# A change to a kernel

A Trainium2 kernel in raw Bass. Each change is traced through the code before it is run; then its result is given, and at the end why.

## The inputs

From the reference program:

~~~python
kernel_name = 'mk_flamingo_gated_d1_seqx_r8_3b58e6'
~~~

The reference program's inputs, by name, type and shape:

~~~text
x: float32 [8, 128, 512]
ctx_4096: float32 [8, 128, 512]
mask_BxSxS2_bk0: bool [8, 128, 128]
g_xattn: float32 [1]
g_ffn: float32 [1]
L0_xattn_position_bias: float32 [32, 128, 128]
L0_xattn_ln_weight: float32 [512]
L0_xattn_w_q: float32 [4096, 512]
L0_xattn_w_k: float32 [4096, 512]
L0_xattn_w_v: float32 [4096, 512]
L0_xattn_w_out: float32 [512, 4096]
L0_ffn_base_W: float32 [512, 512]
L0_ffn_gate_W: float32 [28, 512]
L0_ffn_lora_A: float32 [28, 8, 512]
L0_ffn_lora_B: float32 [28, 512, 8]
~~~

## The kernel

This version passes the check below. Parts that the changes do not touch are left out, as marked.

~~~python
from contextlib import ExitStack
import concourse.bass as bass
from concourse import mybir
F32 = mybir.dt.float32
F32R = mybir.dt.float32r
U8 = mybir.dt.uint8
U32 = mybir.dt.uint32
ALU = mybir.AluOpType
ACT = mybir.ActivationFunctionType
AX = mybir.AxisListType
P = 128
B, S, D = 8, 128, 512
H, DH = 32, 128
# ... lines 14 to 17 left out
T = B * S
C = D // P
HP = 2
NPH = H // HP
HALF = T // 2
UNITS = HP * 2
BU = B // 2
QK = 2 * UNITS
VC = B // 2
PROJ = QK + VC
BANKS = 4
WQ, WK, WV, WO = range(4)
WN = C * HP * DH
ER = E * R
ERH = ER // 2
G = B // 2
LG = 256
def build(nc, x, ctx_t, weights, bias, mask, g_x, g_f, ln_w, out):
    ctx = ExitStack()
    with ctx:
        def sb(name, shape, dt=F32):
            return ctx.enter_context(nc.sbuf_tensor(name, shape, dt))
        def sem(name):
            return ctx.enter_context(nc.semaphore(name))
        def bank(name):
            return ctx.enter_context(nc.psum_tensor(name, [P, 512], F32))
        xt_hi, xt_lo = sb("xt_hi", [P, C, T], F32R), sb("xt_lo", [P, C, T], F32R)
        ct_hi, ct_lo = sb("ct_hi", [P, C, T], F32R), sb("ct_lo", [P, C, T], F32R)
        w_hi, w_lo = sb("w_hi", [P, 4, WN], F32R), sb("w_lo", [P, 4, WN], F32R)
        w_raw = sb("w_raw", [P, 4, WN])
        qt, kt = sb("qt", [P, HP, T]), sb("kt", [P, HP, T])
        v_sb = sb("v_sb", [P, B, HP * DH])
        at_hi, at_lo = sb("at_hi", [P, HP, T], F32R), sb("at_lo", [P, HP, T], F32R)
# ... lines 51 to 59 left out
        ident = sb("ident", [P, P])
        lnw = sb("lnw", [P, D])
        gates = sb("gates", [P, 2])
# ... lines 63 to 76 left out
        score_ps = [bank(f"score_ps{i}") for i in range(2)]
        turn_ps, pv_ps = bank("turn_ps"), bank("pv_ps")
        proj_ps = [bank(f"proj_ps{i}") for i in range(BANKS)]
        ctx_raw = [t[:, i, :] for t in (qt, kt) for i in range(HP)]
        xn = comb[:, :, :, :].rearrange("p h (a b) s -> p (h a) (b s)", b=D // S)
        xf = v_sb[:, :, :].rearrange("p (i n) d -> p i (n d)", n=2)
        result = probs[:, :, :, :].rearrange("p n b s -> p n (b s)")
        x_again = [w_raw[:, i // 2, (i % 2) * D:(i % 2 + 1) * D] for i in range(6)] + [qt[:, 0, i * D:(i + 1) * D] for i in range(2)]
# ... lines 85 to 96 stand in the diff
        w_hi_done = [sem(f"w_hi_done{k}") for k in range(4)]
        w_lo_done = [sem(f"w_lo_done{k}") for k in range(4)]
        ctx_hi_done, ctx_lo_done = sem("ctx_hi_done"), sem("ctx_lo_done")
        ident_zero, ident_done, pow_const, ids_done = sem("ident_zero"), sem("ident_done"), sem("pow_const"), sem("ids_done")
        dve_step = sem("dve_step")
        var_done, rstd0_done = sem("var_done"), sem("rstd0_done")
        xn_done, xt_turned = sem("xn_done"), sem("xt_turned")
        xt_hi_done, xt_lo_done = sem("xt_hi_done"), sem("xt_lo_done")
        acc_done = sem("acc_done")
        mask_done, comb_done, tanh_done = sem("mask_done"), sem("comb_done"), sem("tanh_done")
        proj_done, proj_copied = sem("proj_done"), sem("proj_copied")
        scores_done, biased, max_done = sem("scores_done"), sem("biased"), sem("max_done")
# ... lines 109 to 115 stand in the diff
        hg_done, hg_turned, hg_hi_done, hg_lo_done = sem("hg_done"), sem("hg_turned"), sem("hg_hi_done"), sem("hg_lo_done")
        ffn_done, final_done = sem("ffn_done"), sem("final_done")
        block = ctx.enter_context(nc.Block())
        @block.sync
        def _(sp):
            def load_w(k, p):
                sp.dma_start(w_raw[:, k, :], weights[p, k] if isinstance(p, int)
# ... lines 123 to 136 stand in the diff
            load_w(WO, 0)
            def refill(p):
                for k in (WQ, WK, WV):
                    sp.wait_ge(w_lo_done[k], p + 1)
                    load_w(k, p + 1)
            def refill_out(p):
                sp.wait_ge(w_lo_done[WO], p + 1)
                load_w(WO, p + 1)
            with sp.Fori(0, NPH - 1) as p:
                refill(p)
# ... lines 147 to 157 stand in the diff
            for i in range(B):
                sp.wait_ge(final_done, i + 1)
                sp.dma_start(out[i], result[:, i % UNITS, :]).then_inc(stored[i % UNITS], 16)
            for s in stored:
                sp.wait_ge(s, 16 * (B // UNITS))
        @block.gpsimd
        def _(pool):
            pool.memset(ident[:, :], 0.0).then_inc(ident_zero, 1)
            pool.wait_ge(ident_zero, 1)
            pool.affine_select(out=ident[:, :], in_=ident[:, :], compare_op=ALU.not_equal, fill=1.0, base=0,
                               pattern=[[-1, P]], channel_multiplier=1).then_inc(ident_done, 1)
# ... lines 169 to 182 stand in the diff
            def inverse_root(n, v, r):
                pool.wait_ge(var_done, n)
# ... lines 185 to 187 left out
            for g in range(2):
                at = slice(g * G, (g + 1) * G)
                inverse_root(2 * g + 1, var_e[:, at], rstd[:, at])
# ... lines 191 to 206 stand in the diff
                if g == 0:
# ... lines 208 to 219 stand in the diff
            def q_or_k(m):
                u, t = m // 2, (qt, kt)[m % 2]
                return t[:, u % HP, (u // HP) * HALF:(u // HP + 1) * HALF]
            def v_dst(m):
                return v_sb[:, 2 * m:2 * m + 2, :].rearrange("p b d -> p (b d)")
            def exps(a, u):
                act.wait_ge(max_done, a * UNITS + (u + 1))
                for i in range(BU):
# ... lines 228 to 261 stand in the diff
                a = p - 1
                def chunk(n):
                    copy_proj(p, n, n % BANKS, q_or_k(n) if n < QK else v_dst(n - QK))
# ... lines 265 to 273 left out
                lead_at(a, 1)
                for n in (4, 5, 6):
                    chunk(n)
# ... lines 277 to 297 stand in the diff
                    act.wait_ge(xf_turned, i - G + 1)
                act.activation(xf[:, i % G, :], acc[:, i, :], ACT.Identity, bias=shift[:, i:i + 1],
                               scale=rstd[:, i:i + 1]).then_inc(xf_done, 1)
            def lead_xf(i):
                act.wait_ge(xf_turned, i + 1)
                act.activation(xt_hi[:, :, i * P:(i + 1) * P], score_ps[i % 2][:, :].rearrange("p (c s) -> p c s", c=C),
                               ACT.Copy).then_inc(xf_hi_done, 1)
            def exp_gap(g):
                act.wait_ge(gap_done, g + 1)
                act.activation(e_gap[:, g * G:(g + 1) * G], gap[:, g * G:(g + 1) * G], ACT.Exp).then_inc(e_gap_done, 1)
            def lead_hg(n):
                act.wait_ge(hg_turned, n + 1)
                if n:
                    act.wait_ge(ffn_done, 2 * n)
# ... lines 312 to 321 stand in the diff
                lead_xf(i)
            exp_gap(0)
            lead_hg(0)
            exp_gap(1)
            for n in range(1, B // 2):
                lead_hg(n)
        @block.vector
        def _(dve):
            steps = [0]
            def ordered(ins):
                steps[0] += 1
                ins.then_inc(dve_step, 1)
                dve.wait_ge(dve_step, steps[0])
            def refine(n, r, v, t):
                dve.wait_ge(rstd0_done, n)
                ordered(dve.tensor_tensor(t, r, r, ALU.mult))
                ordered(dve.scalar_tensor_tensor(out=t, in0=t, scalar=-0.5, in1=v, op0=ALU.mult, op1=ALU.mult))
                ordered(dve.scalar_tensor_tensor(out=r, in0=t, scalar=1.5, in1=r, op0=ALU.add, op1=ALU.mult))
            def variances(i0):
# ... lines 341 to 386 stand in the diff
                dve.wait_ge(scores_done, a * UNITS + (u + 1))
                dve.wait_ge(comb_done, a * HP + (j + 1))
                dve.tensor_tensor(probs[:, u, :, :], score_ps[u % 2][:, :].rearrange("p (b s) -> p b s", b=BU),
                                  comb[:, j, t * BU:(t + 1) * BU, :], ALU.add).then_inc(biased, 1)
                dve.wait_ge(biased, a * UNITS + (u + 1))
                dve.tensor_reduce(neg_max[:, u, :], probs[:, u, :, :], AX.X, ALU.max, negate=True).then_inc(max_done, 1)
            def normalise(a, u):
                t = u // HP
                dve.wait_ge(exp_done, a * UNITS + (u + 1))
                dve.reciprocal(row_scale[:, u, :], row_sum[:, u, :]).then_inc(scaled, 1)
                dve.wait_ge(scaled, a * (2 * UNITS) + (2 * u + 1))
                dve.tensor_tensor(row_scale[:, u, :], row_scale[:, u, :], row_any[:, t * BU:(t + 1) * BU],
                                  ALU.mult).then_inc(scaled, 1)
                dve.wait_ge(scaled, a * (2 * UNITS) + (2 * u + 2))
                dve.tensor_tensor(probs[:, u, :, :], probs[:, u, :, :],
                                  row_scale[:, u, :].unsqueeze(2).to_broadcast([P, BU, S]), ALU.mult).then_inc(probs_done, 1)
# ... lines 403 to 413 stand in the diff
            def iteration(a):
                add_bias(a, 0)
                add_bias(a, 1)
# ... lines 417 to 424 left out
                rest_at(a, 1)
                normalise(a, 3)
                copy_turned(a, 2)
# ... lines 428 to 451 stand in the diff
                refine(5 + g, rstd[:, at], var_e[:, at], newton[:, at])
                dve.scalar_tensor_tensor(out=shift[:, at], in0=mean_var[:, at, 0], scalar=-1.0, in1=rstd[:, at],
                                         op0=ALU.mult, op1=ALU.mult).then_inc(shift_done, 1)
            def best(g):
# ... lines 456 to 459 left out
                at = slice(g * G, (g + 1) * G)
# ... lines 461 to 465 left out
            def gate(g):
                at = slice(g * G, (g + 1) * G)
# ... lines 468 to 483 left out
            def rest_hg(n):
                dve.wait_ge(hg_hi_done, n + 1)
                dve.tensor_tensor(hgt_lo[:, :, :, :], hgt_ps, hgt_hi[:, :, :, :].bitcast(F32),
                                  ALU.subtract).then_inc(hg_lo_done, 1)
            def finish(i):
                dve.wait_ge(ffn_done, i + 1)
                if i >= UNITS:
# ... lines 491 to 542 stand in the diff
            finish(1)
            rest_hg(1)
            gate(1)
            finish(2)
            finish(3)
            for n in (2, 3):
                rest_hg(n)
                finish(2 * n)
# ... lines 551 to 578 stand in the diff
                    pe.wait_ge(biased, a * UNITS + (u - 1))
                for i in range(BU):
                    b = t * BU + i
                    mm = pe.matmul(score_ps[u % 2][:, i * S:(i + 1) * S], qt[:, j, b * S:(b + 1) * S], kt[:, j, b * S:(b + 1) * S],
                                   start=True, stop=True)
                mm.then_inc(scores_done, 1)
            def turn(a, u):
                pe.wait_ge(probs_done, a * UNITS + (u + 1))
                for i in range(BU):
                    mm = pe.transpose(turn_ps[:, i * S:(i + 1) * S], probs[:, u, i, :], ident[:, :])
                mm.then_inc(turned, 1)
            def pv(a, u):
                j, t = u % HP, u // HP
                pe.wait_ge(turn_copied, a * UNITS + (u + 1))
                if u:
                    pe.wait_ge(at_split, a * UNITS + u)
                for i in range(BU):
                    b = t * BU + i
# ... lines 597 to 638 stand in the diff
                    if n < BANKS:
                        pe.wait_ge(acc_done, (p - 1) * B + (B - BANKS + n + 1))
                    else:
                        pe.wait_ge(proj_copied, p * PROJ + (n - BANKS + 1))
                    if n == 0:
                        pe.wait_ge(w_lo_done[WQ], p + 1)
                    if n == 1:
                        pe.wait_ge(w_lo_done[WK], p + 1)
# ... lines 647 to 657 stand in the diff
                pv(a, 0)
                turn(a, 1)
                scores(a, 3)
                chunk(4)
                pv(a, 1)
                chunk(5)
                turn(a, 2)
                chunk(6)
                pv(a, 2)
# ... lines 667 to 698 stand in the diff
                    pe.wait_ge(xf_lo_done, i - 1)
                for c in range(C):
                    mm = pe.transpose(score_ps[i % 2][:, c * P:(c + 1) * P], xf[:, i % G, c * P:(c + 1) * P], ident[:, :])
                mm.then_inc(xf_turned, 1)
            def rows(i):
                return lambda s, c: xt2[s][:, c, i * P:(i + 1) * P]
            def logits(i):
# ... lines 706 to 717 stand in the diff
                    for m, (l, r) in enumerate(((0, 0), (1, 0), (0, 1))):
                        pe.matmul(o, rows(i)(l, c), base_w[r][:, c, :], start=(c == 0 and m == 0), stop=False)
            def turn_hg(n):
# ... lines 721 to 723 left out
                for i in range(2):
                    for e in range(2):
                        mm = pe.transpose(hgt_ps[:, i, e, :], hg[:, (2 * n + i) % G, e * ERH:(e + 1) * ERH], ident[:, :])
                mm.then_inc(hg_turned, 1)
            def lora(i):
                pe.wait_ge(hg_lo_done, i // 2 + 1)
                o = proj_ps[i % 3][:, :]
                for e in range(2):
# ... lines 732 to 748 stand in the diff
            lora(0)
            lora(1)
# ... lines 751 to 764 left out
def kernel(**inputs):
# ... lines 766 to 771 left out
    weights = np.zeros((NPH + 1, 4, P, WN), np.float32)
# ... lines 773 to 775 left out
    base = a["L0_ffn_base_W"].T.reshape(C, P, D).transpose(1, 0, 2).reshape(P, 2, WN)
# ... lines 777 to 780 left out
    weights[NPH, 2] = lg.reshape(C, P, LG).transpose(1, 0, 2).reshape(P, WN)
# ... lines 782 to 797 left out
~~~

## The check

Each version is built for the chip and then run in the instruction-level simulator with its race detector on. The run must end, and the outputs must be finite and agree with the reference within bounds. A version can fail by a data race, a semaphore race, a deadlock, NaN or inf, wrong values, a read of memory that it has not written, or a refusal by the build. The simulator fills memory that was never written with NaN and refuses most reads of bytes that still belong to an earlier tile.

## Change 1, to the kernel above

~~~diff
--- before.py
+++ after.py
@@ -85,12 +85,19 @@
         base_w = [w[:, 0:2, :].rearrange("p a (c n) -> p (a c) n", n=D) for w in (w_hi, w_lo)]
         lg_w = [w[:, 2, :].rearrange("p (c n) -> p c n", n=LG) for w in (w_hi, w_lo)]
         lb_w = [w[0:ERH, 3, :].rearrange("p (e n) -> p e n", n=D) for w in (w_hi, w_lo)]
+        xn_ps = [score_ps[0], score_ps[1], turn_ps, pv_ps]
+        at_last = (ct_hi, ct_lo)
+        wo_last = (ct_hi[:, HP, :], ct_lo[:, HP, :])
+        LAST = NPH - 1
+        def half(t):
+            return slice(t * HALF, (t + 1) * HALF)
         def lg_ps(i):
             return (turn_ps, pv_ps)[i % G // 2][:, (i % 2) * LG:(i % 2 + 1) * LG]
         hgt_ps = proj_ps[3][0:ERH, :].rearrange("p (i e s) -> p i e s", i=2, e=2)
         x_in = [sem(f"x_in{i}") for i in range(4)]
-        ctx_in = [sem(f"ctx_in{i}") for i in range(C)]
+        ctx_in = [[sem(f"ctx_in{c}_{t}") for c in range(C)] for t in range(2)]
         w_in = [sem(f"w_in{k}") for k in range(4)]
+        wk_half_in, wk_half_hi, wk_half_lo = sem("wk_half_in"), sem("wk_half_hi"), sem("wk_half_lo")
         bias_in, mask_in, small_in = sem("bias_in"), sem("mask_in"), sem("small_in")
         x2_in = [sem(f"x2_in{i}") for i in range(B)]
         stored = [sem(f"stored{i}") for i in range(UNITS)]
@@ -109,7 +116,7 @@
         exp_done, scaled, probs_done = sem("exp_done"), sem("scaled"), sem("probs_done")
         turned, turn_copied = sem("turned"), sem("turn_copied")
         pv_done, at_hi_done, at_split = sem("pv_done"), sem("at_hi_done"), sem("at_split")
-        out_done = sem("out_done")
+        out_done, first_share = sem("out_done"), sem("first_share")
         resid_done, shift_done = sem("resid_done"), sem("shift_done")
         xf_done, xf_turned, xf_hi_done, xf_lo_done = sem("xf_done"), sem("xf_turned"), sem("xf_hi_done"), sem("xf_lo_done")
         logits_done, gap_done, e_gap_done = sem("logits_done"), sem("gap_done"), sem("e_gap_done")
@@ -123,14 +130,24 @@
                              else weights[bass.ds(p, 1), k].rearrange("a p n -> p (a n)")).then_inc(w_in[k], 16)
             def load_x(i):
                 sp.dma_start(acc[:, 2 * i:2 * i + 2, :], x[2 * i:2 * i + 2].rearrange("b s d -> s b d")).then_inc(x_in[i], 16)
-            load_w(WK, 0)
+            def load_ctx(c, t):
+                sp.dma_start(ctx_raw[c][:, half(t)], ctx_t[c][:, half(t)]).then_inc(ctx_in[t][c], 16)
+            sp.dma_start(w_raw[:, WK, 0:WN // 2], weights[0, WK][:, 0:WN // 2]).then_inc(wk_half_in, 16)
+            load_ctx(0, 0)
+            load_ctx(1, 0)
+            sp.dma_start(w_raw[:, WK, WN // 2:WN], weights[0, WK][:, WN // 2:WN]).then_inc(w_in[WK], 16)
+            load_ctx(2, 0)
+            load_ctx(3, 0)
             for c in range(C):
-                sp.dma_start(ctx_raw[c], ctx_t[c]).then_inc(ctx_in[c], 16)
+                load_ctx(c, 1)
             load_x(0)
             load_x(1)
             load_w(WV, 0)
             load_x(2)
             load_x(3)
+            sp.dma_start(lnw[:, :], ln_w.rearrange("(a n) -> a n", a=1).to_broadcast([P, D])).then_inc(small_in, 16)
+            sp.dma_start(gates[:, 0:1], g_x.rearrange("(a n) -> a n", a=1).to_broadcast([P, 1])).then_inc(small_in, 16)
+            sp.dma_start(gates[:, 1:2], g_f.rearrange("(a n) -> a n", a=1).to_broadcast([P, 1])).then_inc(small_in, 16)
             load_w(WQ, 0)
             sp.dma_start(mask_u8[:, :, :], mask.rearrange("b q k -> q b k")).then_inc(mask_in, 16)
             sp.dma_start(bias_sb[:, :, :], bias[0]).then_inc(bias_in, 16)
@@ -147,11 +164,15 @@
                 sp.wait_ge(comb_done, p * HP + HP)
                 sp.dma_start(bias_sb[:, :, :], bias[bass.ds(p + 1, 1)].rearrange("a q h k -> q (a h) k")).then_inc(bias_in, 16)
                 refill_out(p)
-            refill(NPH - 1)
-            refill_out(NPH - 1)
-            for i in range(6):
+            refill(LAST)
+            def load_x_again(i):
                 sp.wait_ge(w_lo_done[i // 2], NPH + 1)
                 sp.dma_start(x_again[i], x[i]).then_inc(x2_in[i], 16)
+            for i in range(G):
+                load_x_again(i)
+            refill_out(LAST)
+            for i in range(G, 6):
+                load_x_again(i)
             sp.wait_ge(scores_done, UNITS * NPH)
             for i in range(6, B):
                 sp.dma_start(x_again[i], x[i]).then_inc(x2_in[i], 16)
@@ -169,14 +190,16 @@
             pool.memset(pow_half[:, :], -0.5).then_inc(pow_const, 1)
             pool.iota(expert_id[:, :], pattern=[[1, E]], base=0, channel_multiplier=0,
                       allow_small_or_imprecise_dtypes=True).then_inc(ids_done, 1)
-            def rest(k, p):
+            def rest(k, p, hi=None, lo=None):
+                hi, lo = (w_hi[:, k, :], w_lo[:, k, :]) if hi is None else (hi, lo)
                 pool.wait_ge(w_hi_done[k], p + 1)
-                pool.tensor_tensor(w_lo[:, k, :], w_raw[:, k, :], w_hi[:, k, :].bitcast(F32),
-                                   ALU.subtract).then_inc(w_lo_done[k], 1)
+                pool.tensor_tensor(lo, w_raw[:, k, :], hi.bitcast(F32), ALU.subtract).then_inc(w_lo_done[k], 1)
             def add_mask(p, first):
                 pool.wait_ge(bias_in, (p + 1) * 16)
                 for j in range(HP):
-                    if not first:
+                    if first:
+                        pool.wait_ge(xt_turned, G + (j + 1) * (G // HP))
+                    else:
                         pool.wait_ge(biased, (p - 1) * UNITS + (HP + j + 1))
                     pool.tensor_tensor(comb[:, j, :, :], mask_add[:, :, :],
                                        bias_sb[:, j:j + 1, :].to_broadcast([P, B, S]), ALU.add).then_inc(comb_done, 1)
@@ -191,16 +214,20 @@
                 inverse_root(2 * g + 2, var_e[:, at], rms[:, at])
             rest(WQ, 0)
             pool.wait_ge(mask_done, 1)
-            pool.wait_ge(xt_turned, B)
             add_mask(0, True)
             for k in (WQ, WK, WV):
                 rest(k, 1)
             rest(WO, 0)
-            with pool.Fori(1, NPH) as p:
+            with pool.Fori(1, LAST) as p:
                 add_mask(p, False)
                 for k in (WQ, WK, WV):
                     rest(k, p + 1)
                 rest(WO, p)
+            add_mask(LAST, False)
+            rest(WQ, NPH)
+            rest(WK, NPH)
+            rest(WO, LAST, *wo_last)
+            rest(WV, NPH)
             for g in range(2):
                 at = slice(g * G, (g + 1) * G)
                 inverse_root(5 + g, var_e[:, at], rstd[:, at])
@@ -208,12 +235,9 @@
                     rest(WO, NPH)
         @block.scalar
         def _(act):
-            act.dma_start(lnw[:, :], ln_w.rearrange("(a n) -> a n", a=1).to_broadcast([P, D])).then_inc(small_in, 16)
-            act.dma_start(gates[:, 0:1], g_x.rearrange("(a n) -> a n", a=1).to_broadcast([P, 1])).then_inc(small_in, 16)
-            act.dma_start(gates[:, 1:2], g_f.rearrange("(a n) -> a n", a=1).to_broadcast([P, 1])).then_inc(small_in, 16)
-            def lead(k, p):
+            def lead(k, p, hi=None):
                 act.wait_ge(w_in[k], (p + 1) * 16)
-                act.activation(w_hi[:, k, :], w_raw[:, k, :], ACT.Copy).then_inc(w_hi_done[k], 1)
+                act.activation(w_hi[:, k, :] if hi is None else hi, w_raw[:, k, :], ACT.Copy).then_inc(w_hi_done[k], 1)
             def copy_proj(p, n, i, dst):
                 act.wait_ge(proj_done, p * PROJ + (n + 1))
                 act.activation(dst, proj_ps[i][:, :], ACT.Copy).then_inc(proj_copied, 1)
@@ -228,34 +252,50 @@
                     e = act.activation(probs[:, u, i, :], probs[:, u, i, :], ACT.Exp,
                                        bias=neg_max[:, u, i:i + 1], accum_out=row_sum[:, u, i:i + 1])
                 e.then_inc(exp_done, 1)
-            def lead_at(a, u):
+            def lead_at(a, u, hi=at_hi):
                 act.wait_ge(pv_done, a * UNITS + (u + 1))
-                act.activation(at_hi[:, u % HP, (u // HP) * HALF:(u // HP + 1) * HALF], pv_ps[:, :],
-                               ACT.Copy).then_inc(at_hi_done, 1)
+                act.activation(hi[:, u % HP, half(u // HP)], pv_ps[:, :], ACT.Copy).then_inc(at_hi_done, 1)
             def lead_xt(i):
                 act.wait_ge(xt_turned, i + 1)
-                act.activation(xt_hi[:, :, i * P:(i + 1) * P], score_ps[i % 2][:, :].rearrange("p (c s) -> p c s", c=C),
+                act.activation(xt_hi[:, :, i * P:(i + 1) * P], xn_ps[i % G][:, :].rearrange("p (c s) -> p c s", c=C),
                                ACT.Copy).then_inc(xt_hi_done, 1)
             act.wait_ge(pow_const, 1)
             act.activation(warm[:, :], pow_half[:, 0:1], ACT.Exp)
-            lead(WK, 0)
+            def lead_ctx(c, t):
+                act.wait_ge(ctx_in[t][c], 16)
+                act.activation(ct_hi[:, c, half(t)], ctx_raw[c][:, half(t)], ACT.Copy).then_inc(ctx_hi_done, 1)
+            act.wait_ge(wk_half_in, 16)
+            act.activation(w_hi[:, WK, 0:WN // 2], w_raw[:, WK, 0:WN // 2], ACT.Copy).then_inc(wk_half_hi, 1)
+            lead_ctx(0, 0)
+            lead_ctx(1, 0)
+            act.wait_ge(w_in[WK], 16)
+            act.activation(w_hi[:, WK, WN // 2:WN], w_raw[:, WK, WN // 2:WN], ACT.Copy).then_inc(w_hi_done[WK], 1)
+            lead_ctx(2, 0)
+            lead_ctx(3, 0)
             for c in range(C):
-                act.wait_ge(ctx_in[c], 16)
-                act.activation(ct_hi[:, c, :], ctx_raw[c], ACT.Copy).then_inc(ctx_hi_done, 1)
+                lead_ctx(c, 1)
+            for m in range(UNITS - 1):
+                copy_proj(0, m, m % BANKS, q_or_k(2 * m + 1))
             lead(WV, 0)
-            for m in range(UNITS):
-                copy_proj(0, m, m % BANKS, q_or_k(2 * m + 1))
-            lead(WQ, 0)
+            copy_proj(0, UNITS - 1, UNITS - 1, q_or_k(2 * UNITS - 1))
+            for m in range(2):
+                copy_proj(0, UNITS + m, m, v_dst(m))
             act.wait_ge(small_in, 48)
             act.activation(tanh_g[:, :], gates[:, :], ACT.Tanh).then_inc(tanh_done, 1)
-            for g in range(2):
-                for m in range(g * VC // 2, (g + 1) * VC // 2):
-                    copy_proj(0, UNITS + m, m % BANKS, v_dst(m))
-                for i in range(g * G, (g + 1) * G):
-                    lead_xt(i)
-            for m in range(UNITS):
-                copy_proj(0, UNITS + VC + m, m % BANKS, q_or_k(2 * m))
-            for k in (WQ, WK, WV):
+            lead(WQ, 0)
+            lead_xt(0)
+            lead_xt(1)
+            copy_proj(0, UNITS + 2, 2, v_dst(2))
+            lead_xt(2)
+            lead_xt(3)
+            copy_proj(0, UNITS + 3, 0, q_or_k(0))
+            for i in range(G, B):
+                lead_xt(i)
+            for m in range(1, UNITS):
+                copy_proj(0, UNITS + 3 + m, m % 3, q_or_k(2 * m))
+            lead(WQ, 1)
+            copy_proj(0, PROJ - 1, 3, v_dst(3))
+            for k in (WK, WV):
                 lead(k, 1)
             lead(WO, 0)
             def iteration(p):
@@ -277,21 +317,35 @@
                 lead_at(a, 2)
                 chunk(7)
                 lead_at(a, 3)
+                if isinstance(p, int):
+                    return
                 for n in range(QK, PROJ):
                     chunk(n)
                 for k in (WQ, WK, WV):
                     lead(k, p + 1)
                 act.wait_ge(out_done, p * B)
                 lead(WO, p)
-            with act.Fori(1, NPH) as p:
+            with act.Fori(1, LAST) as p:
                 iteration(p)
-            exps(NPH - 1, 0)
-            exps(NPH - 1, 1)
-            exps(NPH - 1, 2)
-            lead_at(NPH - 1, 0)
-            exps(NPH - 1, 3)
-            for u in (1, 2, 3):
-                lead_at(NPH - 1, u)
+            iteration(LAST)
+            def last_v(m):
+                copy_proj(LAST, QK + m, m, v_dst(m))
+            lead(WQ, NPH)
+            lead(WK, NPH)
+            last_v(0)
+            exps(LAST, 0)
+            last_v(1)
+            last_v(2)
+            exps(LAST, 1)
+            last_v(3)
+            lead(WO, LAST, wo_last[0])
+            lead_at(LAST, 0, at_last[0])
+            exps(LAST, 2)
+            lead(WV, NPH)
+            lead_at(LAST, 1, at_last[0])
+            exps(LAST, 3)
+            lead_at(LAST, 2, at_last[0])
+            lead_at(LAST, 3, at_last[0])
             def norm_xf(i):
                 act.wait_ge(shift_done, i // G + 1)
                 if i >= G:
@@ -312,10 +366,10 @@
                 act.activation(hgt_hi[:, :, :, :], hgt_ps, ACT.Copy).then_inc(hg_hi_done, 1)
             for i in range(G):
                 norm_xf(i)
-            act.wait_ge(out_done, NPH * B)
-            lead(WO, NPH)
             for i in range(G):
                 lead_xf(i)
+            act.wait_ge(first_share, B)
+            lead(WO, NPH)
             for i in range(G, B):
                 norm_xf(i)
             for i in range(G, B):
@@ -341,46 +395,71 @@
                 for i in range(i0, i0 + G):
                     ordered(dve.bn_aggr(mean_var[:, i, :], stats[:, i, :]))
                 dve.tensor_scalar(var_e[:, i0:i0 + G], mean_var[:, i0:i0 + G, 1], EPS, None, ALU.add).then_inc(var_done, 1)
-            def rest_ctx(c):
-                dve.wait_ge(ctx_hi_done, c + 1)
-                dve.tensor_tensor(ct_lo[:, c, :], ctx_raw[c], ct_hi[:, c, :].bitcast(F32), ALU.subtract).then_inc(ctx_lo_done, 1)
-            dve.wait_ge(w_hi_done[WK], 1)
-            dve.tensor_tensor(w_lo[:, WK, :], w_raw[:, WK, :], w_hi[:, WK, :].bitcast(F32), ALU.subtract).then_inc(w_lo_done[WK], 1)
+            def rest_ctx(c, t):
+                dve.wait_ge(ctx_hi_done, t * C + c + 1)
+                dve.tensor_tensor(ct_lo[:, c, half(t)], ctx_raw[c][:, half(t)], ct_hi[:, c, half(t)].bitcast(F32),
+                                  ALU.subtract).then_inc(ctx_lo_done, 1)
+            def rest_wk(at, hi_done, lo_done):
+                dve.wait_ge(hi_done, 1)
+                dve.tensor_tensor(w_lo[:, WK, at], w_raw[:, WK, at], w_hi[:, WK, at].bitcast(F32), ALU.subtract).then_inc(lo_done, 1)
+            rest_wk(slice(0, WN // 2), wk_half_hi, wk_half_lo)
+            rest_ctx(0, 0)
+            rest_ctx(1, 0)
+            rest_wk(slice(WN // 2, WN), w_hi_done[WK], w_lo_done[WK])
+            rest_ctx(2, 0)
+            rest_ctx(3, 0)
             for c in range(C):
-                rest_ctx(c)
-            def rest_xt(i, hi_done, lo_done):
+                rest_ctx(c, 1)
+            def rest_xt(i, hi_done, lo_done, banks):
                 dve.wait_ge(hi_done, i + 1)
-                dve.tensor_tensor(xt_lo[:, :, i * P:(i + 1) * P], score_ps[i % 2][:, :].rearrange("p (c s) -> p c s", c=C),
+                dve.tensor_tensor(xt_lo[:, :, i * P:(i + 1) * P], banks[i % len(banks)][:, :].rearrange("p (c s) -> p c s", c=C),
                                   xt_hi[:, :, i * P:(i + 1) * P].bitcast(F32), ALU.subtract).then_inc(lo_done, 1)
-            for g in range(2):
-                at = slice(g * G, (g + 1) * G)
-                tiles = range(g * G, (g + 1) * G)
-                for i in tiles:
-                    if i % 2 == 0:
-                        dve.wait_ge(x_in[i // 2], 16)
+            def group(g):
+                return slice(g * G, (g + 1) * G), range(g * G, (g + 1) * G)
+            def x_stats(n):
+                dve.wait_ge(x_in[n], 16)
+                for i in (2 * n, 2 * n + 1):
                     st = dve.bn_stats(stats[:, i, :], acc[:, i, :])
-                ordered(st)
-                variances(g * G)
+                return st
+            def rms_variances(g):
+                at, _ = group(g)
                 refine(2 * g + 1, rstd[:, at], var_e[:, at], newton[:, at])
                 ordered(dve.tensor_tensor(newton[:, at], rstd[:, at], rstd[:, at], ALU.mult))
                 ordered(dve.tensor_tensor(newton[:, at], newton[:, at], mean_var[:, at, 1], ALU.mult))
                 dve.tensor_scalar(var_e[:, at], newton[:, at], EPS, None, ALU.add).then_inc(var_done, 1)
+            def norm_x(g):
+                at, tiles = group(g)
                 refine(2 * g + 2, rms[:, at], var_e[:, at], newton[:, at])
-                for i in tiles:
+                if g == 0:
+                    dve.wait_ge(small_in, 48)
+                def layer(i):
                     dve.tensor_scalar(acc[:, i, :], acc[:, i, :], mean_var[:, i, 0:1], rstd[:, i:i + 1],
                                       ALU.subtract, ALU.mult).then_inc(acc_done, 1)
-                if g == 0:
-                    dve.wait_ge(small_in, 48)
+                layer(tiles[0])
                 for i in tiles:
+                    if i + 1 in tiles:
+                        layer(i + 1)
                     dve.wait_ge(acc_done, i + 1)
                     if g:
                         dve.wait_ge(xt_turned, i - G + 1)
                     dve.scalar_tensor_tensor(out=xn[:, i % G, :], in0=acc[:, i, :], scalar=rms[:, i:i + 1], in1=lnw[:, :],
                                              op0=ALU.mult, op1=ALU.mult).then_inc(xn_done, 1)
-                for i in tiles:
-                    rest_xt(i, xt_hi_done, xt_lo_done)
+            x_stats(0)
+            ordered(x_stats(1))
+            variances(0)
+            x_stats(2)
+            rms_variances(0)
+            ordered(x_stats(3))
+            variances(G)
+            norm_x(0)
+            rms_variances(1)
+            for i in range(G):
+                rest_xt(i, xt_hi_done, xt_lo_done, xn_ps)
+            norm_x(1)
             dve.wait_ge(mask_in, 16)
             dve.tensor_scalar(mask_add[:, :, :], mask_u8[:, :, :], 1.0, -NEG, ALU.subtract, ALU.mult).then_inc(mask_done, 1)
+            for i in range(G, B):
+                rest_xt(i, xt_hi_done, xt_lo_done, xn_ps)
             ordered(dve.tensor_reduce(row_any[:, :], mask_u8[:, :, :], AX.X, ALU.max))
             def add_bias(a, u):
                 j, t = u % HP, u // HP
@@ -403,11 +482,10 @@
             def copy_turned(a, u):
                 dve.wait_ge(turned, a * UNITS + (u + 1))
                 dve.tensor_copy(probs_t[:, :, :], turn_ps[:, :].rearrange("p (b s) -> p b s", b=BU)).then_inc(turn_copied, 1)
-            def rest_at(a, u):
+            def rest_at(a, u, hi=at_hi, lo=at_lo):
                 dve.wait_ge(at_hi_done, a * UNITS + (u + 1))
-                half = slice((u // HP) * HALF, (u // HP + 1) * HALF)
-                dve.tensor_tensor(at_lo[:, u % HP, half], pv_ps[:, :], at_hi[:, u % HP, half].bitcast(F32),
-                                  ALU.subtract).then_inc(at_split, 1)
+                to = (slice(0, P), u % HP, half(u // HP))
+                dve.tensor_tensor(lo[to], pv_ps[:, :], hi[to].bitcast(F32), ALU.subtract).then_inc(at_split, 1)
             def add_out(a, b):
                 dve.wait_ge(out_done, a * B + (b + 1))
                 dve.tensor_tensor(acc[:, b, :], proj_ps[b % BANKS][:, :], acc[:, b, :], ALU.add).then_inc(acc_done, 1)
@@ -428,24 +506,26 @@
                 rest_at(a, 2)
                 copy_turned(a, 3)
                 rest_at(a, 3)
+                if isinstance(a, int):
+                    return
                 for b in range(B):
                     add_out(a, b)
-            with dve.Fori(0, NPH - 1) as a:
+            with dve.Fori(0, LAST - 1) as a:
                 iteration(a)
-            last = NPH - 1
+            iteration(LAST - 1)
             dve.wait_ge(tanh_done, 1)
-            dve.wait_ge(acc_done, B * NPH)
+            dve.wait_ge(acc_done, B * LAST)
             def residual(i):
                 dve.wait_ge(x2_in[i], 16)
                 dve.scalar_tensor_tensor(out=acc[:, i, :], in0=acc[:, i, :], scalar=tanh_g[:, 0:1], in1=x_again[i],
                                          op0=ALU.mult, op1=ALU.add).then_inc(resid_done, 1)
             def last_out(i):
                 dve.wait_ge(resid_done, i + 1)
-                dve.wait_ge(out_done, last * B + i + 1)
+                dve.wait_ge(out_done, (LAST - 1) * B + i + 1)
                 dve.scalar_tensor_tensor(out=acc[:, i, :], in0=proj_ps[i % BANKS][:, :], scalar=tanh_g[:, 0:1],
                                          in1=acc[:, i, :], op0=ALU.mult, op1=ALU.add).then_inc(acc_done, 1)
             def statistics(i):
-                dve.wait_ge(acc_done, B * NPH + i + 1)
+                dve.wait_ge(acc_done, B * LAST + i + 1)
                 return dve.bn_stats(stats[:, i, :], acc[:, i, :])
             def second_norm(g):
                 at = slice(g * G, (g + 1) * G)
@@ -491,52 +571,57 @@
                     dve.wait_ge(stored[i % UNITS], 16 * (i // UNITS))
                 dve.scalar_tensor_tensor(out=result[:, i % UNITS, :], in0=proj_ps[i % 3][:, :], scalar=tanh_g[:, 1:2],
                                          in1=acc[:, i, :], op0=ALU.mult, op1=ALU.add).then_inc(final_done, 1)
-            add_bias(last, 0)
-            add_bias(last, 1)
-            normalise(last, 0)
-            add_bias(last, 2)
-            normalise(last, 1)
-            copy_turned(last, 0)
-            add_bias(last, 3)
-            rest_at(last, 0)
-            copy_turned(last, 1)
-            normalise(last, 2)
-            rest_at(last, 1)
+            def last_rest(u):
+                rest_at(LAST, u, *at_last)
+            def out_and_statistics(i):
+                last_out(i)
+                return statistics(i)
+            def rest_xf(i):
+                rest_xt(i, xf_hi_done, xf_lo_done, score_ps)
+            add_bias(LAST, 0)
+            normalise(LAST, 0)
+            add_bias(LAST, 1)
+            copy_turned(LAST, 0)
+            normalise(LAST, 1)
             residual(0)
+            add_bias(LAST, 2)
+            last_rest(0)
+            copy_turned(LAST, 1)
+            normalise(LAST, 2)
             residual(1)
-            normalise(last, 3)
-            last_out(0)
+            add_bias(LAST, 3)
+            last_rest(1)
             residual(2)
-            copy_turned(last, 2)
-            last_out(1)
+            normalise(LAST, 3)
+            copy_turned(LAST, 2)
             residual(3)
-            rest_at(last, 2)
-            copy_turned(last, 3)
-            statistics(0)
-            last_out(2)
-            statistics(1)
-            last_out(3)
-            rest_at(last, 3)
-            statistics(2)
-            ordered(statistics(3))
+            out_and_statistics(0)
+            last_rest(2)
+            out_and_statistics(1)
+            copy_turned(LAST, 3)
+            out_and_statistics(2)
+            last_rest(3)
+            ordered(out_and_statistics(3))
             variances(0)
-            for i in range(G, B):
+            residual(4)
+            second_norm(0)
+            for i in range(5, B):
                 residual(i)
-            second_norm(0)
-            for i in range(G, B):
-                last_out(i)
-                st = statistics(i)
-            ordered(st)
+            out_and_statistics(4)
+            rest_xf(0)
+            rest_xf(1)
+            out_and_statistics(5)
+            rest_xf(2)
+            rest_xf(3)
+            out_and_statistics(6)
+            ordered(out_and_statistics(7))
             variances(G)
-            rest_xt(0, xf_hi_done, xf_lo_done)
             second_norm(1)
-            for i in range(1, G):
-                rest_xt(i, xf_hi_done, xf_lo_done)
             dve.wait_ge(ids_done, 1)
             best(0)
+            gate(0)
             for i in range(G, B):
-                rest_xt(i, xf_hi_done, xf_lo_done)
-            gate(0)
+                rest_xf(i)
             rest_hg(0)
             best(1)
             finish(0)
@@ -551,28 +636,28 @@
                 finish(2 * n + 1)
         @block.tensor
         def _(pe):
-            def split_product(o, lhs, rhs, terms, each=None):
+            def split_product(o, lhs, rhs, terms, each=None, start=True, stop=True):
                 for n in range(terms):
                     if each:
                         each(n)
                     for m, (l, r) in enumerate(((0, 0), (1, 0), (0, 1))):
-                        mm = pe.matmul(o, lhs(l, n), rhs(r, n), start=(n == 0 and m == 0), stop=(n == terms - 1 and m == 2))
+                        mm = pe.matmul(o, lhs(l, n), rhs(r, n), start=(start and n == 0 and m == 0),
+                                       stop=(stop and n == terms - 1 and m == 2))
                 return mm
             w2, xt2, ct2, at2 = (w_hi, w_lo), (xt_hi, xt_lo), (ct_hi, ct_lo), (at_hi, at_lo)
             def q_or_k(m, i, each=None):
                 u, k, act2 = m // 2, (WQ, WK)[m % 2], (xt2, ct2)[m % 2]
-                j, half = u % HP, slice((u // HP) * HALF, (u // HP + 1) * HALF)
+                j = u % HP
                 mm = split_product(proj_ps[i][:, :], lambda s, c: w2[s][:, k, c * HP * DH + j * DH:c * HP * DH + (j + 1) * DH],
-                                   lambda s, c: act2[s][:, c, half], C, each)
+                                   lambda s, c: act2[s][:, c, half(u // HP)], C, each)
                 mm.then_inc(proj_done, 1)
-                return mm
+            def v_one(b, i):
+                return split_product(proj_ps[i][:, (b % 2) * HP * DH:(b % 2 + 1) * HP * DH],
+                                     lambda s, c: ct2[s][:, c, b * P:(b + 1) * P],
+                                     lambda s, c: w2[s][:, WV, c * HP * DH:(c + 1) * HP * DH], C)
             def v_pair(m, i):
-                for b in (2 * m, 2 * m + 1):
-                    mm = split_product(proj_ps[i][:, (b % 2) * HP * DH:(b % 2 + 1) * HP * DH],
-                                       lambda s, c: ct2[s][:, c, b * P:(b + 1) * P],
-                                       lambda s, c: w2[s][:, WV, c * HP * DH:(c + 1) * HP * DH], C)
-                mm.then_inc(proj_done, 1)
-                return mm
+                v_one(2 * m, i)
+                v_one(2 * m + 1, i).then_inc(proj_done, 1)
             def scores(a, u):
                 j, t = u % HP, u // HP
                 if u >= 2:
@@ -597,42 +682,68 @@
                     mm = pe.matmul(pv_ps[:, i * S:(i + 1) * S], v_sb[:, b, j * DH:(j + 1) * DH], probs_t[:, i, :],
                                    start=True, stop=True)
                 mm.then_inc(pv_done, 1)
-            def out_proj(p, b, projected):
+            def out_proj(p, b, opens=False):
                 pe.wait_ge(at_split, p * UNITS - (HP if b < BU else 0))
                 if b < BANKS:
-                    if projected:
-                        pe.wait_ge(proj_copied, p * PROJ + (QK + b + 1))
-                    else:
-                        pe.wait_ge(acc_done, p * B + (b + 1 + BANKS - B))
+                    pe.wait_ge(proj_copied, p * PROJ + (QK + b + 1))
                 else:
                     pe.wait_ge(acc_done, p * B + (b + 1 - BANKS))
                 mm = split_product(proj_ps[b % BANKS][:, :], lambda s, j: at2[s][:, j, b * P:(b + 1) * P],
-                                   lambda s, j: w2[s][:, WO, j * D:(j + 1) * D], HP)
+                                   lambda s, j: w2[s][:, WO, j * D:(j + 1) * D], HP, stop=not opens)
+                mm.then_inc(first_share if opens else out_done, 1)
+            def last_out(b):
+                pe.wait_ge(at_split, NPH * UNITS - (HP if b < BU else 0))
+                mm = split_product(proj_ps[b % BANKS][:, :], lambda s, j: at_last[s][:, j, b * P:(b + 1) * P],
+                                   lambda s, j: wo_last[s][:, j * D:(j + 1) * D], HP, start=False)
                 mm.then_inc(out_done, 1)
-                return mm
             def turn_xn(i):
                 pe.wait_ge(xn_done, i + 1)
-                if i >= 2:
-                    pe.wait_ge(xt_lo_done, i - 1)
+                if i >= G:
+                    pe.wait_ge(xt_lo_done, i - G + 1)
                 for c in range(C):
-                    mm = pe.transpose(score_ps[i % 2][:, c * P:(c + 1) * P], xn[:, i % G, c * P:(c + 1) * P], ident[:, :])
+                    mm = pe.transpose(xn_ps[i % G][:, c * P:(c + 1) * P], xn[:, i % G, c * P:(c + 1) * P], ident[:, :])
                 mm.then_inc(xt_turned, 1)
-            pe.wait_ge(w_lo_done[WK], 1)
+            def k_pieces(t):
+                def wait(c):
+                    if t == 0 and c == 0:
+                        pe.wait_ge(wk_half_lo, 1)
+                    if t == 0 and c == 2:
+                        pe.wait_ge(w_lo_done[WK], 1)
+                    pe.wait_ge(ctx_lo_done, t * C + c + 1)
+                return wait
             for m in range(UNITS):
-                q_or_k(2 * m + 1, m, (lambda c: pe.wait_ge(ctx_lo_done, c + 1)) if m == 0 else None)
+                q_or_k(2 * m + 1, m, k_pieces(m // HP) if m % HP == 0 else None)
             pe.wait_ge(ident_done, 1)
             pe.wait_ge(w_lo_done[WV], 1)
-            for g in range(2):
-                for m in range(g * VC // 2, (g + 1) * VC // 2):
-                    pe.wait_ge(proj_copied, m + 1)
-                    v_pair(m, m)
-                for i in range(g * G, (g + 1) * G):
-                    turn_xn(i)
+            for m in range(3):
+                pe.wait_ge(proj_copied, m + 1)
+                v_one(2 * m, m)
+                if m == 2:
+                    turn_xn(0)
+                    turn_xn(1)
+                v_one(2 * m + 1, m).then_inc(proj_done, 1)
+            turn_xn(2)
+            turn_xn(3)
+            pe.wait_ge(proj_copied, UNITS)
+            v_one(6, 3)
             pe.wait_ge(w_lo_done[WQ], 1)
-            for m in range(UNITS):
-                pe.wait_ge(proj_copied, UNITS + m + 1)
-                pe.wait_ge(xt_lo_done, (m // HP + 1) * G)
-                q_or_k(2 * m, m)
+            pe.wait_ge(xt_lo_done, G)
+            pe.wait_ge(proj_copied, UNITS + 1)
+            q_or_k(0, 0)
+            turn_xn(4)
+            turn_xn(5)
+            def turn_rows(c):
+                if c == 2:
+                    turn_xn(6)
+                    turn_xn(7)
+            pe.wait_ge(proj_copied, UNITS + 2)
+            q_or_k(2, 1, turn_rows)
+            pe.wait_ge(proj_copied, UNITS + 3)
+            pe.wait_ge(xt_lo_done, B)
+            q_or_k(4, 2)
+            pe.wait_ge(proj_copied, UNITS + 4)
+            q_or_k(6, 0)
+            v_one(7, 3).then_inc(proj_done, 1)
             def iteration(p):
                 a = p - 1
                 def chunk(n):
@@ -647,11 +758,12 @@
                     if n == QK:
                         pe.wait_ge(w_lo_done[WV], p + 1)
                     return q_or_k(n, n % BANKS) if n < QK else v_pair(n - QK, n % BANKS)
-                pe.wait_ge(proj_copied, p * PROJ)
+                pe.wait_ge(proj_copied, p * PROJ - 1)
                 scores(a, 0)
                 scores(a, 1)
                 for n in (0, 1, 2):
                     chunk(n)
+                pe.wait_ge(proj_copied, p * PROJ)
                 turn(a, 0)
                 scores(a, 2)
                 chunk(3)
@@ -667,32 +779,46 @@
                 turn(a, 3)
                 chunk(7)
                 pv(a, 3)
+                if isinstance(p, int):
+                    return chunk
                 for n in range(QK, PROJ):
                     chunk(n)
                 pe.wait_ge(w_lo_done[WO], p)
                 for b in range(B):
-                    out_proj(p, b, True)
-            with pe.Fori(1, NPH) as p:
+                    out_proj(p, b)
+            with pe.Fori(1, LAST) as p:
                 iteration(p)
-            last = NPH - 1
+            chunk = iteration(LAST)
+            chunk(QK)
+            pe.wait_ge(proj_copied, LAST * PROJ + QK)
+            scores(LAST, 0)
+            chunk(QK + 1)
+            scores(LAST, 1)
+            chunk(QK + 2)
+            turn(LAST, 0)
+            chunk(QK + 3)
+            scores(LAST, 2)
             pe.wait_ge(proj_copied, NPH * PROJ)
-            for u in range(UNITS):
-                scores(last, u)
-            turn(last, 0)
-            pv(last, 0)
-            turn(last, 1)
-            pv(last, 1)
+            pv(LAST, 0)
+            pe.wait_ge(w_lo_done[WO], LAST)
+            out_proj(LAST, 0, True)
+            turn(LAST, 1)
+            out_proj(LAST, 1, True)
+            scores(LAST, 3)
+            pv(LAST, 1)
+            out_proj(LAST, 2, True)
+            out_proj(LAST, 3, True)
+            turn(LAST, 2)
             pe.wait_ge(w_lo_done[WO], NPH)
-            out_proj(NPH, 0, False)
-            out_proj(NPH, 1, False)
-            turn(last, 2)
-            out_proj(NPH, 2, False)
-            pv(last, 2)
-            turn(last, 3)
-            out_proj(NPH, 3, False)
-            pv(last, 3)
-            for b in range(BU, B):
-                out_proj(NPH, b, False)
+            last_out(0)
+            pv(LAST, 2)
+            last_out(1)
+            turn(LAST, 3)
+            last_out(2)
+            pv(LAST, 3)
+            last_out(3)
+            for b in range(BANKS, B):
+                out_proj(LAST, b, True)
             def turn_xf(i):
                 pe.wait_ge(xf_done, i + 1)
                 if i >= 2:
@@ -706,12 +832,14 @@
                 pe.wait_ge(xf_lo_done, i + 1)
                 if i >= G:
                     pe.wait_ge(hg_done, G)
+                else:
+                    pe.wait_ge(at_split, NPH * UNITS)
                 split_product(lg_ps(i), rows(i), lambda s, c: lg_w[s][:, c, :], C).then_inc(logits_done, 1)
             def base(i):
                 if i >= 3:
                     pe.wait_ge(final_done, i - 2)
                 else:
-                    pe.wait_ge(acc_done, B * (NPH + 1))
+                    pe.wait_ge(acc_done, B * LAST + BANKS + i + 1)
                 pe.wait_ge(xf_lo_done, i + 1)
                 o = proj_ps[i % 3][:, :]
                 for c in range(C):
@@ -732,17 +860,24 @@
                     for m, (l, r) in enumerate(((0, 0), (1, 0), (0, 1))):
                         mm = pe.matmul(o, (hgt_hi, hgt_lo)[l][:, i % 2, e, :], lb_w[r][:, e, :], start=False, stop=(e == 1 and m == 2))
                 mm.then_inc(ffn_done, 1)
+            last_out(4)
+            turn_xf(0)
+            turn_xf(1)
+            last_out(5)
+            turn_xf(2)
+            turn_xf(3)
             for k in (WQ, WK, WV):
                 pe.wait_ge(w_lo_done[k], NPH + 1)
-            for i in range(G):
-                turn_xf(i)
+            last_out(6)
+            last_out(7)
             for i in range(G):
                 logits(i)
+            base(0)
+            base(1)
             for i in range(G, B):
                 turn_xf(i)
-            for i in range(3):
-                base(i)
             turn_hg(0)
+            base(2)
             for i in range(G, B):
                 logits(i)
             pe.wait_ge(w_lo_done[WO], NPH + 1)
~~~

### Trace

1. Hunks in order.
- Names: `xn_ps` of four banks, `at_last`/`wo_last` in ct_hi/ct_lo, `LAST` = 15, `half`, new semaphores.
- SP: WK and ctx arrive in halves, the small loads move here, and `x_again` 0..3 precede `refill_out(LAST)`.
- Pool: finer `add_mask` wait; last trip peeled.
- ACT: new prologue; peeled last trip; `first_share` replaces `out_done` before `lead(WO, NPH)`.
- DVE: interleaved prologue, peeled end, tail reordered with `gate(0)` before `rest_xf(4..7)`.
- PE: `v_one`, reordered prologue, out-projection opened by pair 14 and closed by pair 15, new tail.

2. Does K start on missing data? WN = 4*2*128 = 1024, so the first half of WK is c = 0, 1. `k_pieces(0)` waits `wk_half_lo` at c = 0, `w_lo_done[WK]` at c = 2, and `ctx_lo_done` 1..4; m = 2 waits 5..8. The K copy into `kt` overwrites raw ctx c = 2, 3 of one half, after `proj_done`, hence after DVE read that half. This closes.

3. Prologue banks. `proj_done` runs 1..4 for K, 5..7 for v0..v2, 8..11 for q0, q2, q4, q6, and 12 for v3. ACT copies n = 7 from bank 0, 8 from 1, 9 from 2, 10 from 0, 11 from 3, matching PE. Bank reuse: q0 waits copied 5 (v0, bank 0), q2 waits 6, q4 waits 7, q6 waits 8. `v_one(6, 3)` waits 4. All match. `lead(WQ, 1)` follows the copy n = 10, so every WQ read is over.

4. Is comb overwritten while it holds xn? Slots 0, 1 are comb[:, 0] and slots 2, 3 are comb[:, 1]. Pool waits `xt_turned` 6, then 8: tiles 4, 5, then 6, 7 have left. `turn_xn(4)` waits `xt_lo_done` 1 for its bank. Variance counts run 1, 2, 3, 4 on both DVE and Pool. PE waits `xt_lo_done` B before q4, which also frees the score banks.

5. Loop entry: PE waits `p * PROJ - 1` = 11 at p = 1; chunks 0..2 use banks 0..2, already copied. Bank 3 comes after the later wait for 12. A middle trip, p = 7, has its banks freed by `acc_done` 48 + 5..7.

6. Peeled counts. The loop gives `out_done` 14*8 = 112 and `acc_done` 8 + 112 = 120 = `B * LAST`. DVE `last_out(0)` waits 113. `w_lo_done[WO]` is 15 after p = 14, 16 after the `wo_last` split, 17 after `rest(WO, NPH)`. `out_proj(LAST, 4, True)` waits `acc_done` 121, made by DVE `last_out(0)`. Each bank has one open group; `start=False` then adds where the first share set the bits, as the Trainium skill's PSUM page states.

7. Does `wo_last` or `at_last` destroy ct still being read? ACT writes both after `last_v(3)`, which waits `proj_done` 192, so all V products are done. `lead(WO, NPH)` waits `first_share` 8, after all reads of `w_hi[WO]`. Closed.

8. Last attention: could `turn(LAST, 3)` overwrite turn_ps before `copy_turned(LAST, 2)`, now that `normalise(LAST, 3)` comes before that copy? `pv(LAST, 2)` stands before `turn(LAST, 3)` and waits `turn_copied` 63, closing it. `logits` waits `at_split` 64 before reusing turn_ps and pv_ps.

9. Final tiles 0..3. PE `turn_xf(2)` waits `xf_lo_done` 1. DVE reaches `rest_xf(0)` after `out_and_statistics(4)`, whose `last_out(4)` PE issues first. `last_out(5)` then precedes `turn_xf(2)`, and DVE needs it only after `rest_xf(1)`. ACT leads xf 0..3, then WO; Pool proceeds to `inverse_root(6)`. This runs.

10. Final tiles 4..7, after the move. DVE now has:
`best(0)`
`gate(0)`
`for i in range(G, B): rest_xf(i)`.
The old order had the rests before `gate(0)`. What does `gate(0)` need? Its body is left out, but ACT makes `e_gap` from `gap` with `e_gap_done`, and `best(g)`, which precedes it, must produce `gap`. No other printed consumer fits: `rest_hg` and `finish` are printed without it, and PE cannot turn hg until gates exist. So `gate(0)` is where `e_gap_done` 1 is awaited; the exact line is unseen.

11. When does ACT increment it? The ACT tail is `norm_xf(4..7)`, then `for i in range(G, B): lead_xf(i)`, then `exp_gap(0)`. So `lead_xf(7)` must pass first, waiting `xf_turned` 8. The ACT queue is strict FIFO on the Trainium skill's PSUM page, and a wait blocks the later instructions in its stream.

12. Can PE deliver `xf_turned` 8 without the rests? `turn_xf(i)` has `pe.wait_ge(xf_lo_done, i - 1)`: i = 4 waits 3 and i = 5 waits 4, both satisfied by tiles 0..3. i = 6 waits 5, and the fifth increment is `rest_xf(4)`. That is behind `gate(0)` on DVE. Thus `xf_turned` stops at 6; ACT passes `lead_xf(4)` and `lead_xf(5)`, then waits for 7 in `lead_xf(6)`; `exp_gap(0)` is never reached; DVE stays in `gate(0)`.

13. Does any escape exist? `xf_lo_done` is incremented only by `rest_xf`, since `rest_xt` for x uses `xt_lo_done`. The ACT hunk changes only where `lead(WO, NPH)` stands and leaves `exp_gap(0)` after the second lead loop. The PE hunk places `turn_hg(0)` and `logits(4..7)` after the stuck turn, so they supply nothing. The cycle is DVE gate → ACT exp_gap → ACT lead_xf(6) → PE turn_xf(6) → DVE rest_xf(4) → DVE gate.

14. Weighing: no race or wrong count appeared in the prologue or the peeled trip. The cycle is independent of timing, resting only on `gate(0)` needing its own exponential. The forecast is that the simulator will stop in the final FFN stage with DVE, ACT and PE waiting on one another.

Verdict before the run: it deadlocks (chance of passing: 4 in 100).

### Result

The version deadlocked.

~~~text
DeadlockException: Deadlock detected!
simulate(): machine quiescent with 30 timeline(s) still parked — deadlock:
  core 0 I-1084: parked on SemWait { wait: SyncWait { sync_type: semaphore, id: 182, ant_name: Some("e_gap_done"), wait_mode: sem_ge_imm, wait_value: Some(1), wait_reg: None }, receive_overhead_ns: 7 }
  core 0 I-141: parked on SemWait { wait: SyncWait { sync_type: semaphore, id: 188, ant_name: Some("final_done"), wait_mode: sem_ge_imm, wait_value: Some(1), wait_reg: None }, receive_overhead_ns: 0 }
  core 0 I-2431: parked on SemWait { wait: SyncWait { sync_type: semaphore, id: 179, ant_name: Some("xf_lo_done"), wait_mode: sem_ge_imm, wait_value: Some(5), wait_reg: None }, receive_overhead_ns: 29 }
[cut]
~~~

## Trying a fix

Steps 10 to 13 found this cycle: `e_gap_done` 1 matches `gate(0)`, `xf_lo_done` 5 matches `turn_xf(6)`; `final_done` 1 is SP waiting downstream. The message is cut. `exp_gap(0)` ahead of the last leads supplies the increment and keeps `gate(0)` early.

~~~diff
--- before.py
+++ after.py
@@ -373,7 +373,7 @@
             for i in range(G, B):
                 norm_xf(i)
+            exp_gap(0)
             for i in range(G, B):
                 lead_xf(i)
-            exp_gap(0)
             lead_hg(0)
             exp_gap(1)
~~~

After `norm_xf(7)`, `exp_gap(0)` needs `best(0)`, likely fed by `logits(0..3)`, which PE issues before `turn_xf(4)`. `gate(0)` then passes, and the leads and rests of tiles 4 to 7 advance together. No count changes, and `exp_gap(1)` still precedes `lead_hg(1)`. The risks are an unseen dependency or aliasing in the left-out gate body, and a race that the deadlock hid; both seem modest. Chance of passing: 85 in 100.

The patched version passed the check.

The pass confirms that the patched version runs to the end with agreeing outputs in the simulator (it was not run on a chip). The patch cures the fault and keeps `gate(0)` early. It gives up `lead_xf(4)` and `lead_xf(5)` running before `gap_done` 1; `exp_gap(0)` between `lead_xf(5)` and `lead_xf(6)` should, by the printed waits, keep them free (not run). The try's "matches `gate(0)`" rests on a left-out body.

## Why change 1 failed

A wait holds back every later instruction of its engine's stream. The message prints two waits of the cycle, for `e_gap_done` 1 and `xf_lo_done` 5; ACT's own wait is not among the printed lines and follows from the code. Before the change DVE ran the rests of tiles 4..7 ahead of `gate(0)`, so the late `exp_gap(0)` on ACT was safe. A chip would hang as well (not run): the Trainium skill's page "Debugging Trainium Hangs" names unsatisfiable semaphore waits as a usual cause.

The trace in hindsight. The forecast was right, by the real cause. Step 12 decided it, with 13 closing the cycle; its waits of 3, 4 and 5, and `xf_turned` stopping at 6, recount correctly.

Step 5's "48 + 5..7" covers only chunks 0..2; chunk 3 waits 48 + 8 at p = 7. Step 8's "now that" is wrong: in the kernel before change 1, `normalise(last, 3)` already stood before `copy_turned(last, 2)`; its closing argument holds. Step 7's "ACT writes both" holds only for the parts in `ct_hi`: Pool and DVE write those in `ct_lo`, each after ACT's increment. Step 13's "changes only where" leaves out that ACT's wait before `lead(WO, NPH)` changed too, from `out_done` to `first_share`, as step 1 says; `exp_gap(0)` does stay after the second lead loop.

Step 10 inferred the unseen bodies of `best` and `gate`. The message confirms a wait for `e_gap_done` 1, which fits, though it does not print the function. The pass of the patched version bears out the cycle, and agrees with the trace's finding no race or wrong count in the prologue and the peeled trip.

To carry over. When a block on one engine is moved ahead of work that another engine waits for, follow every wait inside the moved block to its producer, and check that neither that producer nor anything queued before it needs, directly or through another engine, the work now left behind the block.
